# A change to a kernel

A Trainium2 kernel in raw Bass. Each change is traced through the code before it is run; then its result is given, and at the end why.

## The inputs

From the reference program:

~~~python
kernel_name = 'mk_seq_preln_d1_jaxref_r4_d8db09'
~~~

The reference program's inputs, by name, type and shape:

~~~text
L0_attn_x: float32 [8, 1024, 512]
L0_attn_W_to_kv: float32 [128, 512]
L0_attn_W_compress: float32 [64, 128]
L0_attn_ln_gamma: float32 [64]
L0_attn_ln_beta: float32 [64]
L0_attn_W_q_comp: float32 [64, 64]
L0_attn_W_kv_comp: float32 [128, 64]
L0_attn_W_comp2lat: float32 [128, 64]
L0_attn_W_out_res: float32 [512, 128]
L0_attn_b_out_res: float32 [512]
L0_ffn_W1: float32 [2048, 512]
L0_ffn_W2: float32 [512, 2048]
L0_ffn_W3: float32 [2048, 512]
~~~

## The kernel

This version passes the check below. Parts that the changes do not touch are left out, as marked.

~~~python
from collections import namedtuple
from contextlib import ExitStack
import numpy as np
import concourse.bass as bass
from concourse import mybir
F32 = mybir.dt.float32
F32R = mybir.dt.float32r
F16 = mybir.dt.float16
BF16 = mybir.dt.bfloat16
I32 = mybir.dt.int32
ALU = mybir.AluOpType
ACT = mybir.ActivationFunctionType
AX = mybir.AxisListType
NC = 16
NS = 8
NH = 16
NK = NS * NH
EPS = 1e-5
WTK, WCT, WQ, WK, WV, WCL, WOR, GB, BIAS, NSM = 0, 512, 576, 640, 704, 832, 896, 1408, 1410, 1922
HAD, IDN, IDD, MSK, ONE, ONE16, NCST = 0, 128, 256, 320, 576, 577, 578
SJ = (8, 9, 10, 11, 12, 13, 14, 15, 0, 1, 2, 3, 4, 5, 6, 7)
Tile = namedtuple("Tile", "S T O P E PT oh ol")
WFORM = (0, 4, 5, 1, 2, 6, 3)
XPLACE = ((0, 0), (0, 0), (0, 0), (0, 1), (1, 0), (1, 1), (0, 1), (1, 0))
XPART = (0, 1, 2, 3, 4, 5, 6, 6)
ODD = 42
TILE0 = 19
PLAIN = 3
NSLOT = 73
def slots(s, f):
    z = f - (4 if s == 0 else 3)
    return [(c, z - ODD * c) for c in range(2) if 0 <= z - ODD * c < NSLOT]
SCALE_AT = dict(zip((1, 8, 15, 22, 31, 38, 44, 50, 57, 63, 70, 77, 85, 93), range(2, NH)))
DOWN_AT = (1, 3, 4, 6)
QF = 4
P1, P6, P7, P4, P2, P5, P3 = range(7)
# ... lines 37 to 52 stand in the diff
def tile_no(a, t):
    return 4 * a + t + 1
def group_no(a, t, g):
    return 12 * (a // 2) + 4 * (a % 2) + t * (1 + a % 2) + g + 1
def groups(a):
    return 1 + a % 2
def part_no(a, t, g):
    return group_no(a, t, g) - 12
def pt_no(a, t):
    return 32 * (tile_no(a, t) - 8)
def tile_slot(a, t):
    return TILE0 + (6 + 2 * (a % 2)) * t
def end_slot(a):
    return tile_slot(a, 3) + 7
def gu_no(k, i):
    return 7 * k + i + 1
def xf_no(s, i):
    return 7 * s + i + 2 if s else (0, 4, 5, 1, 6, 3, 7, 2)[i] + 1
def t_no(s, i):
    return 4 * s + ({1: 1, 4: 2, 2: 3, 6: 4} if s else {1: 1, 2: 2, 4: 3, 6: 4})[i]
def wform_no(h, part):
    return 2 * h + part + 2
def sevens(k):
    return k
def xload_no(s, i):
    return 32 * ((3, 2, 2)[i % 3] * (s - 1) + i // 3 + 1)
def d_no(q, t):
    return 8 * q + t + 1
# ... lines 81 to 86 stand in the diff
def unit_no(q, u):
    return 14 * (q - QF) + u + 1
def form_no(q, i):
    return 7 * (q - QF) + i
def copy_no(q, u):
    return 8 * (q - QF) + COPIED.index(u) + 1
# ... lines 93 to 101 stand in the diff
    e = end_slot(a)
    return (e + 1, e + 2, e + 3, e + 4, e + 5, e + 6) if a % 2 else (62, 64, 65, 66, 70, 72)
class Waits:
    def __init__(self, engine):
        self.engine, self.known = engine, {}
    def wait_ge(self, sem, value):
        if self.known.get(sem, 0) < value:
            self.engine.wait_ge(sem, value)
            self.known[sem] = value
class Steps:
    def __init__(self, waits, sem):
        self.waits, self.sem, self.n = waits, sem, 0
    def mark(self, instruction):
        instruction.then_inc(self.sem, 1)
        self.n += 1
        return self.n
    def after(self, n):
        self.waits.wait_ge(self.sem, n)
def build_kernel(nc, x, xT, w13, w13t, w2, small, cst, tab, wscr, w2scr, w2tmp, w2f, out):
    with ExitStack() as ctx:
        def sb(name, shape, dt):
            return ctx.enter_context(nc.sbuf_tensor(name, shape, dt))
        class S:
# ... lines 125 to 136 left out
        SH = sb("SH", [128, 2, 512], F32)
        p5 = sb("p5", [128, 512], F32)
        tabs = sb("tabs", [128, 1024], F32)
        Q = sb("Q", [128, 512], F32R)
        Kh = sb("Kh", [128, 1024], F32R)
        Kl = sb("Kl", [128, 1024], F32R)
        V = sb("V", [128, 8, 128], F16)
# ... lines 144 to 182 left out
        hd = SH[:, 1, :]
# ... lines 184 to 187 left out
        SHO = w2s[:, 0:2048].bitcast(F32).rearrange("p (i c) -> p i c", i=2)
# ... lines 189 to 197 left out
        xs = (wsm[:, 0:512], half[:, 6144:7168].bitcast(F32), SH[:, 0, :], hd)
# ... lines 199 to 223 left out
        def conv_no(a, k):
            return tile_no(a, k) - 4 * PLAIN
        def latent_ready(a):
            return (a_c0, one(a)) if a < PLAIN else (v_c0, one(a) - PLAIN)
# ... lines 228 to 238 left out
        def xsrc(a, k):
# ... lines 240 to 245 left out
            return SH[:, k - 2, :] if a == 0 and k >= 2 else xraw[:, k % 2, :]
# ... lines 247 to 273 left out
            return xquarter(s, *XPLACE[i])
        def xpart(s, i, m):
            if s == 0:
                return XF[:, m, XPART[i], :].rearrange("p (t f c) -> p f t c", t=4, f=2)
            return staging(i, m).rearrange("p (t c) -> p t c", t=4)
        def staging(i, m):
            return ((Ph[:, :], Pl[:, :]), (PT[:, 0, :], PT[:, 1, :]),
                    tuple(PB[:, h * 512:(h + 1) * 512].bitcast(F16) for h in range(2)))[i % 3][m]
        def parts_taken(a, t):
            return (d_PT, pt_no(a, t) - 32) if pt_no(a, t) > 32 else (p_tr, group_no(1, 3, 1))
        def taken(a):
            return (v_pl, part_no(a, 3, groups(a) - 1)) if a > 1 else (p_tr, group_no(1, 3, 1))
        def sh(k):
            return SHO if k >= 4 * QF and k % 2 else SH
        def entry(q, kind, form):
            return PLACE_B[form] if kind else PLACE_A[form][q % 2]
        def part_of(q, kind, form, m):
            e = entry(q, kind, form)
            return HX[e - 16][m] if e >= 16 else HN[:, e, m, :]
        def parts_at(p, i, m):
            fs, q = SPLITS[i], p // 2
            if len(fs) == 1:
                return part_of(q, p % 2, fs[0], m)
# ... lines 297 to 303 stand in the diff
                return (p_d, d_no(q - 1 if kind else q - 2, 7))
            n = 0
            for f in SPLITS[i]:
                two = kind == 0 and PLACE_A[f][0] != PLACE_A[f][1]
                old = q - 2 if two else q - 1
                if old >= QF:
                    n = max(n, unit_no(old, 2 * HFORM.index(f) + 1))
            return (p_u, n) if n else (p_d, d_no(QF - 1, 7))
        def out_part(q, i, j, g):
            s = q // 4
            a = 2 * s + i
            r = home(a, 2 * g)
            rows2 = ring[:, r:r + 2, :] if r < 16 else WX[:, g * 1024:(g + 1) * 1024].rearrange("p (t c) -> p t c", t=2)
            return rows2[:, :, j * 256:(j + 1) * 256]
        def low_done(p, i):
            return (v_lo, low_no(p, i)) if i in (1, 2) else (g_lo, low_no(p, i))
        def emptied(q, u):
            return (a_T, copy_no(q, u)) if u in COPIED else (v_r, add_no(q, u))
        def cuts(w):
            return [(s, min(w, s + 512)) for s in range(0, w, 512)]
        d_small, d_cst, d_tab, d_had = sem("d_small"), sem("d_cst"), sem("d_tab"), sem("d_had")
        d_tmp, d_w2v = sem("d_tmp"), [sem(f"d_w2v{i}") for i in range(2)]
        d_w2 = [sem(f"d_w2{q}") for q in range(4)]
# ... lines 327 to 346 left out
        v_V, v_rk, v_yk, v_rq, v_xq, v_K, v_Q = (sem(f"v_{s}") for s in ("V", "rk", "yk", "rq", "xq", "K", "Q"))
# ... lines 348 to 350 left out
        v_t, v_xf = sem("v_t"), sem("v_xf")
        p_u, a_T, v_r, g_S, g_r, g_lo = sem("p_u"), sem("a_T"), sem("v_r"), sem("g_S"), sem("g_r"), sem("g_lo")
        d_wf, d_tld, d_tst = [sem(f"d_wf{i}") for i in range(3)], sem("d_tld"), sem("d_tst")
# ... lines 354 to 359 left out
        def _(sp):
# ... lines 361 to 374 left out
            def load_xT(a, k):
# ... lines 376 to 379 left out
                elif a == 3:
                    w.wait_ge(v_xf, xf_no(0, 6))
# ... lines 382 to 410 left out
            def load_raw(h):
                if h:
                    w.wait_ge(g_wm, 2 * h)
                sp.dma_start(RAW[:, :, :].rearrange("p f c -> p (f c)"), w13t[:, h, :]).then_inc(d_raw, 16)
            def store_forms(h):
                w.wait_ge(a_wh, wform_no(h, 1))
                w.wait_ge(v_wl, wform_no(h, 1))
                sp.dma_start(wscr[h], WS[:, h % 2].rearrange("p a b c -> p (a b c)")).then_inc(d_wst[h % 2], 16)
            def load_forms(k):
                h = k % NH
                if k < NH + 2:
                    w.wait_ge(d_wst[h % 2], 16 * 8)
                w.wait_ge(p_gu, gu_no(k - 2, 6))
                sp.dma_start(WS[:, h % 2].rearrange("p a b c -> p (a b c)"), wscr[h]).then_inc(d_wld[h % 2], 16)
            def store_w2(i):
                q = (2, 3, 0, 1)[i]
                w.wait_ge(v_w2, 4 * i + 4)
                sp.dma_start(w2scr[q], W2S[:, q % 2].rearrange("p a b c -> p (a b c)")).then_inc(d_w2st[q % 2], 16)
                for f, j, d in ((4, 0, 0), (5, 1, 0), (6, 1, 256)):
                    for r in range(2):
                        sp.dma_start(w2f[q, f].rearrange("p (r m d) -> p r m d", r=2, m=2)[:, r],
                                     W2S[:, q % 2, 2 * r + j, :, d:d + 256]).then_inc(d_w2st[q % 2], 16)
# ... lines 433 to 440 stand in the diff
            def store_sums(x):
                q, r = x // 2, x % 2
                w.wait_ge(v_tl, x + 1)
                sp.dma_start(w2f[q, 0:4].rearrange("f p (r c) -> p f r c", r=2)[:, :, r, :],
                             TP.rearrange("p (f c) -> p f c", f=4)).then_inc(d_tst, 16)
            def load_form2(n):
                q, i = QF + n // 7, n % 7
                if q < 8:
                    w.wait_ge(d_w2st[q % 2], 224)
                    w.wait_ge(d_tst, 16 * (2 * (q % 4) + 2))
                if n < 3:
                    w.wait_ge(p_d, d_no(QF - 2 if n < 2 else QF - 1, 7))
                else:
                    w.wait_ge(p_u, 2 * (n - 3) + 2)
                sp.dma_start(WR[n % 3].rearrange("p r m d -> p (r m d)"), w2f[q % 4, WFILE[i]]).then_inc(d_wf[n % 3], 16)
            def load_w2s(q):
                w.wait_ge(d_w2st[q % 2], 224)
                w.wait_ge(p_d, d_no(q - 2, 7))
                sp.dma_start(W2S[:, q % 2].rearrange("p a b c -> p (a b c)"), w2scr[q % 4]).then_inc(d_w2ld[q % 2], 16)
            def store(s, t):
                a = 2 * s + t // 4
                q = 4 * s + 3
# ... lines 463 to 475 left out
            def load_form(s, i):
                w.wait_ge(p_gu, gu_no(NH * s - 1, i))
                w.wait_ge(a_xf, xf_no(s, i))
                for m in range(2):
                    if m:
                        w.wait_ge(v_xf, xf_no(s, i))
                    sp.dma_start_transpose(XF[:, m, i, :].rearrange("p (b c) -> p b c", c=128), staging(i, m)).then_inc(d_XF[i % 3], 16)
            def attention(a, slot):
                for t in range(4):
                    if slot == tile_slot(a, t) + 2:
                        transposes(a, t, 0)
                    if slot == tile_slot(a, t) + 3:
# ... lines 488 to 531 left out
            for k in range(NK):
                s, h = divmod(k, NH)
                if h == NH - 1 and k + 1 < NK:
                    load_forms(k + 1)
                for j in range(7):
                    if s + 1 < NS:
                        for c, slot in slots(s, 7 * h + j):
# ... lines 539 to 556 left out
                    if j == FORMS_AT.get(h, 0) and h != NH - 1 and NH <= k + 1 < NK:
# ... lines 558 to 568 left out
                    if half_at(k, j) and half_at(k, j)[1] % 4 == 3:
                        n = form_no(half_at(k, j)[0], half_at(k, j)[1] // 4) + 3
                        if n < 7 * (NK // 4 - QF):
                            load_form2(n)
                    if s < 2 and f in TPREP[s]:
                        load_halves(TPREP[s][f])
                    if s < 2 and f - 7 in TPREP[s]:
                        store_sums(TPREP[s][f - 7])
# ... lines 577 to 585 left out
            for n in range(7 * (NK // 4 - QF) - 4, 7 * (NK // 4 - QF)):
# ... lines 587 to 593 left out
        def _(pe):
            w = Waits(pe)
            xfree = yfree = None
            def cproj(a, k):
# ... lines 598 to 606 left out
                xfree = (a_cT, one(a))
            def latent(a):
# ... lines 609 to 611 left out
                n = 64 if a < PLAIN else 128
                w.wait_ge(a_cT, one(a))
# ... lines 614 to 620 left out
            def values(a):
                nonlocal xfree
                b = banks(a)[0].bitcast(F16)
                w.wait_ge(v_V, one(a))
                w.wait_ge(a_small, 1)
                w.wait_ge(a_cT, one(a))
# ... lines 627 to 629 left out
            def proj(a):
                nonlocal xfree, yfree
                b0, b1 = banks(a)
                w.wait_ge(a_VT, one(a))
# ... lines 634 to 640 left out
                yfree, xfree = (v_yk, 2 * one(a)), (v_xq, 2 * one(a))
            def scores(a, t):
# ... lines 643 to 645 left out
                w.wait_ge(v_Q, one(a))
                w.wait_ge(a_k2, one(a))
                w.wait_ge(a_k3, one(a))
# ... lines 649 to 655 left out
                    pe.matmul(XY[:, s:e], q, Kh[:, s:e], start=True, stop=False)
                    m = pe.matmul(XY[:, s:e], q, Kl[:, s:e], start=False, stop=True)
                m.then_inc(p_sc, 1)
                xfree = (a_ex, tile_no(a, t))
                if W > 512:
                    yfree = (a_ex, tile_no(a, t))
            def pv(a, t):
                nonlocal xfree
                ns = 4 * (a % 2) + t + 1
                w.wait_ge(d_PT, pt_no(a, t))
                w.wait_ge(*xfree)
                for s in range(ns):
                    for h in range(2):
                        i = pe.matmul(X[:, 0:128], V[:, s, :], PT[:, h, s * 128:(s + 1) * 128],
                                      start=s == 0 and h == 0, stop=s == ns - 1 and h == 1)
                i.then_inc(p_pv, groups(a))
                xfree = (v_o, tile_no(a, t))
            def outp(a, t):
                nonlocal yfree
                w.wait_ge(v_o, tile_no(a, t))
                w.wait_ge(a_ol, tile_no(a, t))
                w.wait_ge(*yfree)
                pe.matmul(Y, oh[:, :], Mh[:, :], start=True, stop=False)
# ... lines 679 to 686 stand in the diff
                            cproj(a, k)
                if slot == 6:
                    latent(a)
                if slot == 13:
                    values(a)
                if slot == 14:
                    proj(a)
                for t in range(4):
                    at = slot - tile_slot(a, t)
                    if at == 0:
                        scores(a, t)
                    if at == 4 + groups(a):
                        pv(a, t)
                    if at == 5 + groups(a):
                        outp(a, t)
            def cproj1(a, k):
                nonlocal xfree
                b, _ = banks(a)
                w.wait_ge(*xT_loaded(a, k))
                w.wait_ge(a_wf, 1 if a < 2 else 2)
                if k == 0 and a == 1:
                    w.wait_ge(v_wp, 2)
                elif k == 0 and a:
                    w.wait_ge(*xfree)
                pe.matmul(b[0:64, :], (WcF if a < 2 else WcF2)[:, k, :], xsrc(a, k), start=k == 0, stop=k == 3).then_inc(p_cp, 1)
                xfree = (a_cT, one(a))
            def scores1(a, t):
                f, W = own(a, t), max(256, (4 * a + t + 1) * 128)
                q = Q[:, t * 128:(t + 1) * 128]
                w.wait_ge(v_Q, one(a))
                w.wait_ge(a_k2, one(a))
                w.wait_ge(a_k3, one(a))
# ... lines 719 to 733 left out
            def pv1(a, t, g):
# ... lines 735 to 737 left out
                w.wait_ge(v_V, one(a))
# ... lines 739 to 794 left out
            def product(k, i):
                s, h = divmod(k, NH)
                bank = PF[:, (k % 2, 3, k % 2, 1 - k % 2, k % 2, 2, k % 2)[i], :]
                if k == 1:
                    w.wait_ge(v_xf, xf_no(s, i))
# ... lines 800 to 823 left out
            def block_product(bank, f, i, first):
                w.wait_ge(v_xf, xf_no(0, i))
# ... lines 826 to 993 left out
            for k in range(NK):
                s, h = divmod(k, NH)
                for i in range(7):
# ... lines 997 to 1009 left out
                    if s + 1 < NS:
                        for c, slot in slots(s, f):
# ... lines 1012 to 1018 left out
            for v in range(28):
                unit(NK // 4 - 1, v // 2, v % 2)
        @block.scalar
        def _(ac):
# ... lines 1023 to 1028 left out
            def latent(a):
# ... lines 1030 to 1034 left out
                n = 64 if a < PLAIN else 128
                ac.activation(work(a)[2][0:n, :], banks(a)[0][0:n, :], ACT.Copy).then_inc(a_cT, 1)
            def latent2(a):
                w.wait_ge(p_ct, one(a))
# ... lines 1039 to 1041 left out
            def values(a):
                w.wait_ge(p_vt, one(a))
                if a > 1:
                    w.wait_ge(p_pj, one(a) - 1)
                    w.wait_ge(p_sc, tile_no(a - 1, 3))
                ac.activation(vt(a), banks(a)[0].bitcast(F16)[:, 0:512], ACT.Copy, scale=1.0 / 256).then_inc(a_VT, 1)
            def rope_k(a):
                pos = a % 2 * 512
                h = Kh[0:64, pos:pos + 512]
                w.wait_ge(v_rk, one(a))
# ... lines 1052 to 1055 left out
                w.wait_ge(a_kh, one(a))
                ac.activation(Kh[64:128, pos:pos + 512], h.bitcast(F32), ACT.Copy).then_inc(a_k2, 1)
            def keys_low(a):
                pos = a % 2 * 512
                w.wait_ge(v_K, one(a))
                ac.activation(Kl[0:64, pos:pos + 512], Kl[64:128, pos:pos + 512].bitcast(F32), ACT.Copy).then_inc(a_k3, 1)
            def rope_q(a):
                p = PB2 if a == 1 else PB
                w.wait_ge(v_rq, one(a))
# ... lines 1065 to 1067 left out
            def exps(a, t):
# ... lines 1069 to 1071 left out
                w.wait_ge(v_Q, one(a))
                ac.activation(PB[:, 0:width], XY[:, 0:width], ACT.Exp, bias=colt(T - 1, 0), scale=0.125,
# ... lines 1074 to 1081 left out
            def attention(a, slot):
                if slot < 4 and a >= PLAIN:
# ... lines 1084 to 1095 left out
                for t in range(4):
                    at = slot - tile_slot(a, t)
# ... lines 1098 to 1106 left out
            def exps1(a, t):
                f, width = own(a, t), (4 * a + t + 1) * 128
                w.wait_ge(v_mx, tile_no(a, t))
                w.wait_ge(v_Q, one(a))
                if a:
                    w.wait_ge(p_tr, before(t))
                ac.activation(f.E[:, 0:width], f.S[:, 0:width], ACT.Exp, bias=col1(a, t, 0), scale=0.125,
# ... lines 1114 to 1191 left out
            def silu(k, i):
                w.wait_ge(p_gu, gu_no(k, ((3, 5) if k else (2, 5))[i]))
                if k > 4 * QF + 1:
                    p = (k - 3) // 2 if k % 2 else (k - 2) // 2
                    if k % 2 == 0 and i:
                        w.wait_ge(g_S, sum_no(p, 3))
# ... lines 1198 to 1208 left out
            def high(k):
# ... lines 1210 to 1216 left out
                ac.activation(H[:, q % 2, k % 4, 0, :], SH[:, :, :].rearrange("p i c -> p (i c)"), ACT.Copy).then_inc(a_hi, 1)
            def parts_high(p, i):
                if i == 2:
                    w.wait_ge(v_hA, 2 * p + 2)
                    w.wait_ge(v_hE, 2 * p + 2)
                else:
                    w.wait_ge(g_S, sum_no(p, {0: 0, 1: 2, 3: 3}[i]))
                w.wait_ge(*parts_free(p, i))
                ac.activation(parts_at(p, i, 0), parts_from(p, i), ACT.Copy).then_inc(a_hi, 1)
            def take(q, u):
                n = copy_no(q, u)
                w.wait_ge(p_u, unit_no(q, u))
                if n > 2:
                    w.wait_ge(g_r, n - 2)
                ac.activation(TT[:, u % 2, :], PD[:, u % 2, :], ACT.Copy, scale=afs[:, 65:66]).then_inc(a_T, 1)
            def take_at(k, j):
                if done_at(k, j) and done_at(k, j)[1] in COPIED:
                    take(*done_at(k, j))
# ... lines 1235 to 1362 left out
            def fill(k, j):
                s, h = divmod(k, NH)
                f = 7 * h + j
                if s == 0 and f in SPLIT_FIRST:
                    split2(SPLIT_AT[f])
                if s + 1 < NS:
                    for c, slot in slots(s, f):
                        attention(2 * s + 2 + c, slot)
                if s == 0 and f in SCALE_AT:
                    scale_rows(SCALE_AT[f])
                if s == 0 and f in SPLIT_AT and f not in SPLIT_FIRST:
                    split2(SPLIT_AT[f])
                if s < 2 and f - 4 in TPREP[s]:
                    sums_high(TPREP[s][f - 4])
                if s + 1 < NS:
                    if f == 96:
                        tokens_high(s + 1, 0)
                    if f == 103:
                        tokens_high(s + 1, 1)
                    if f == 105:
                        tokens_high(s + 1, 2)
                    if f == 108:
                        tokens_high(s + 1, 3)
                    if f == 109:
                        tokens_high(s + 1, 4)
                    if f == 111:
                        tokens_high(s + 1, 5)
                if s and f == 1:
                    tokens_high(s, 6)
            for k in range(NK):
                s, h = divmod(k, NH)
                split = s == 0 and h < NH - 1
                if k and k % 4 == 0:
                    fill(k - 1, 6)
                if k:
                    copy_b(k)
                if k == 1:
                    tokens_high(0, 4)
                if k and k <= 4 * QF:
# ... lines 1402 to 1458 stand in the diff
            w = Waits(ve)
            sv = Steps(w, v_step)
            def newton(v, y, t, steps, k):
                for _ in range(steps):
                    sv.after(k)
                    k = sv.mark(ve.tensor_tensor(t, y, y, ALU.mult))
                    sv.after(k)
                    k = sv.mark(ve.tensor_tensor(t, t, v, ALU.mult))
                    sv.after(k)
                    k = sv.mark(ve.scalar_tensor_tensor(y, t, 1.5, y, ALU.add, ALU.mult))
                return k
            def guess(v, y, k):
                sv.after(k)
                k = sv.mark(ve.tensor_scalar(y.bitcast(I32), v.bitcast(I32), -0.5, 1597463007.0, ALU.mult, ALU.add))
                sv.mark(ve.tensor_scalar(v, v, -0.5, None, ALU.mult))
                return k
            def half_exponent(e, n, k):
                sv.after(k)
                k = sv.mark(ve.tensor_scalar(n, n, 1e-30, 1e30, ALU.max, ALU.min))
                sv.after(k)
                k = sv.mark(ve.tensor_scalar(e, n.bitcast(I32), 23, None, ALU.logical_shift_right))
                sv.after(k)
# ... lines 1481 to 1498 left out
            def latent_sum(a):
                c3 = work(a)[0].rearrange("p (t c) -> p t c", t=4)
                w.wait_ge(a_c0, one(a))
# ... lines 1502 to 1518 left out
            def norm1_parts(a):
# ... lines 1520 to 1532 left out
                ve.tensor_tensor(vl, cn, vh, ALU.subtract).then_inc(v_V, 1)
            def half_of(i):
                return slice(0, 64) if i else slice(64, 128)
            def rope(a, i):
                pos, p = a % 2 * 512, PB2 if a == 1 else PB
                bank, free = banks(a)[i], (v_xq, v_yk)[i]
                w.wait_ge(p_pj, one(a))
                w.wait_ge(v_V, one(a))
# ... lines 1541 to 1548 left out
            def rope_sum(a, i):
                b = PB2 if a == 1 else PB
                p = b[half_of(i), 0:512]
                w.wait_ge((v_xq, v_yk)[i], 2 * one(a))
                ve.tensor_tensor(p, p, b[half_of(i), 512:1024], ALU.add).then_inc((v_rq, v_rk)[i], 1)
            def rope_low(a, i):
# ... lines 1555 to 1558 left out
                if i:
                    w.wait_ge(a_kh, one(a))
                    ve.tensor_tensor(Kl[64:128, pos:pos + 512], p, Kh[0:64, pos:pos + 512].bitcast(F32), ALU.subtract).then_inc(v_K, 1)
                else:
                    w.wait_ge(a_qh, one(a))
# ... lines 1564 to 1593 left out
                ve.tensor_tensor(l[64:128, :], b[0:64, :], h[0:64, :].bitcast(F32), ALU.subtract).then_inc(v_o, 1)
            def outp(a, t):
                T, xt = tile_no(a, t), xrow(a, t)
                w.wait_ge(p_op, T)
                w.wait_ge(v_ri, T)
                w.wait_ge(g_bias, T)
                ve.scalar_tensor_tensor(xt, Y, colt(T - 1, 2), xt, ALU.mult, ALU.add).then_inc(v_x2, 1)
                w.wait_ge(v_x2, T)
                kept["x2"] = sv.mark(ve.bn_stats(st[:, 160 + 6 * t:166 + 6 * t], xt))
            def norm2(a):
                sv.after(kept["x2"])
                if a:
                    w.wait_ge(v_xs, 4 * a)
                for t in range(4):
                    k = sv.mark(ve.bn_aggr(st[:, 184 + 2 * t:186 + 2 * t], st[:, 160 + 6 * t:166 + 6 * t]))
                sv.after(k)
                var = st[:, 184:192].rearrange("p (t c) -> p t c", t=4)[:, :, 1]
                k = sv.mark(ve.tensor_scalar(st[:, 80:84], var, EPS, 2.0 ** -18, ALU.add, ALU.mult))
                kept["norm2"] = guess(st[:, 80:84], st[:, 84:88], k)
            def norm2_root(a):
                kept["norm2"] = newton(st[:, 80:84], st[:, 84:88], st[:, 88:92], 3, kept["norm2"])
            def xnorm(a, t):
                sv.after(kept["norm2"])
                w.wait_ge(v_xf, xf_no(a // 2 - 1, 6))
                if a in (2, 4):
                    w.wait_ge(d_tst, 32 * a)
                ve.tensor_scalar(XS[:, a % 2, t, :], xrow(a, t), st[:, 184 + 2 * t:185 + 2 * t], st[:, 84 + t:85 + t],
                                 ALU.subtract, ALU.mult).then_inc(v_xs, 1)
            kept = {}
            def attention(a, slot):
                if slot < 4 and a >= PLAIN:
                    conv(a, slot)
                if slot == 6 and a >= PLAIN:
                    latent_sum(a)
                if slot == 7:
                    kept["squares"] = squares(a)
                    xstats(a, (0, 1))
                if slot == 8:
                    kept["stats"] = xstats(a, (2, 3))
                if slot == 9:
                    norm1(a)
                if slot == 10:
                    norm1_root(a)
                if slot == 11:
                    norm1_parts(a)
                if slot == 14:
                    rope(a, 1)
                if slot == 15:
                    rope_sum(a, 1)
                    rope(a, 0)
                if slot == 16:
# ... lines 1645 to 1648 left out
                for t in range(4):
                    at = slot - tile_slot(a, t)
# ... lines 1651 to 1756 left out
            def tokens_low(s, i):
                w.wait_ge(a_xf, xf_no(s, i))
                if s == 0:
                    w.wait_ge(a_nm, norms_in(1, XPART[i]))
                ve.tensor_tensor(xpart(s, i, 1), xblock(s, i), xpart(s, i, 0), ALU.subtract).then_inc(v_xf, 1)
            def tokens_sum(s, i):
                w.wait_ge(v_xs if s else a_xn, tile_no(2 * s + 1, 3))
                w.wait_ge(v_t, t_no(s, i) - 1)
                w.wait_ge(v_xf, xf_no(s, {1: 0, 4: 0 if s else 7, 2: 1, 6: 3}[i]))
                b12, b22 = xquarter(s, 1, 0), xquarter(s, 1, 1)
                u, v = {1: (b12, xblock(s, 0)), 4: (b22, b12), 2: (b22, xblock(s, 1)), 6: (xblock(s, 3), xblock(s, 2))}[i]
                ve.tensor_tensor(xblock(s, i), u, v, ALU.subtract).then_inc(v_t, 1)
            def sum_c(k):
                w.wait_ge(p_gu, gu_no(k, 2))
                w.wait_ge(a_p5, sevens(k))
                w.wait_ge(a_sc2, k)
                ve.tensor_tensor(PF[:, 2, :], PF[:, k % 2, :], p5[:, :], ALU.add).then_inc(v_c, 1)
            def sum_e(k):
                w.wait_ge(p_gu, gu_no(k, 4))
                ve.tensor_tensor(PF[:, 3, :], PF[:, k % 2, :], p5[:, :], ALU.add).then_inc(v_e, 1)
            def hidden(k, i):
                if i:
                    w.wait_ge(a_sc2, k + 1)
                    if k:
                        w.wait_ge(v_e, sevens(k))
                    else:
                        w.wait_ge(p_gu, gu_no(k, 6))
                else:
                    w.wait_ge(a_sb, k + 1)
                    w.wait_ge(p_gu, gu_no(k, 6 if k else 3))
                h = k % NH
                o = sh(k)[:, i, :]
                ve.scalar_tensor_tensor(o, PF[:, (k % 2, 3)[i], :], afs[:, 16 + h:17 + h], o, ALU.mult,
# ... lines 1790 to 1796 stand in the diff
                r = out_part(q, i == P4, i == P3, g)
                w.wait_ge(p_u, unit_no(q, u))
                if i != P4:
                    w.wait_ge(g_r, copy_no(q, g if i == P2 else 2 + g))
                ve.scalar_tensor_tensor(r, PD[:, g, :].rearrange("p (t c) -> p t c", t=2), afs[:, 65:66], r, ALU.mult,
                                        ALU.add).then_inc(v_r, 1)
            def add_at(k, j):
                if done_at(k, j) and done_at(k, j)[1] in ADDED:
                    add_unit(*done_at(k, j))
            def sums_low(x):
                w.wait_ge(a_t, x + 1)
                ve.tensor_tensor(TOUT[:, :, 1, :], TF, TOUT[:, :, 0, :], ALU.subtract).then_inc(v_tl, 1)
            def low_part(k):
                q = k // 4
                w.wait_ge(a_hi, k + 1)
                w.wait_ge(v_hA, k + 1)
                w.wait_ge(v_hE, k + 1)
                ve.tensor_tensor(H[:, q % 2, k % 4, 1, :], SH[:, :, :].rearrange("p i c -> p (i c)"), H[:, q % 2, k % 4, 0, :],
                                 ALU.subtract).then_inc(v_lo, 1)
            def out_rows(q, t):
                if q < 0 or q >= QF:
                    return
                s = q // 4
# ... lines 1820 to 1938 left out
            def fill(k, j):
                s, h = divmod(k, NH)
                f = 7 * h + j
                if s == 0 and f == SUMS_AT:
                    scale2()
                if s == 0 and f in SPLIT_FIRST:
                    split2(SPLIT_AT[f])
                if s + 1 < NS:
                    for c, slot in slots(s, f):
                        attention(2 * s + 2 + c, slot)
                if s == 0:
                    if f == SUMS_AT - 2:
                        scales(4, NH)
                        factors(4, NH)
                        sums()
                    if f in SPLIT_AT and f not in SPLIT_FIRST:
                        split2(SPLIT_AT[f])
                if s < 2 and f - 5 in TPREP[s]:
                    sums_low(TPREP[s][f - 5])
                if s + 1 < NS:
                    if f == 97:
                        tokens_low(s + 1, 0)
                    if f == 102:
                        tokens_sum(s + 1, 1)
                    if f == 103:
                        tokens_sum(s + 1, 4)
                    if f == 104:
                        tokens_low(s + 1, 1)
                        tokens_sum(s + 1, 2)
                    if f == 106:
                        tokens_low(s + 1, 2)
                    if f == 109:
                        tokens_low(s + 1, 3)
                    if f == 110:
                        tokens_low(s + 1, 4)
                        tokens_sum(s + 1, 6)
                if s:
                    if f == 0:
                        tokens_low(s, 5)
                    if f == 2:
                        tokens_low(s, 6)
            for k in range(NK):
# ... lines 1981 to 1986 stand in the diff
                    tokens_low(0, 1)
                    tokens_sum(0, 2)
                if k == 1:
                    tokens_sum(0, 4)
# ... lines 1991 to 2014 stand in the diff
                if k == 1:
# ... lines 2016 to 2034 stand in the diff
        def _(gp):
            w = Waits(gp)
            def bias(a, ts):
                for t in ts:
                    w.wait_ge(v_bn, tile_no(a, t))
                    w.wait_ge(v_bb, 1)
                    gp.tensor_tensor(xrow(a, t), xrow(a, t), bb[:, :], ALU.add).then_inc(g_bias, 1)
            def diagonals(h):
                w.wait_ge(v_sc1, 1 if h < 4 else 2)
                w.wait_ge(d_cst, 16)
                w.wait_ge(p_wb, h)
                for i in range(2):
                    c = 128 + i * 16 + h
                    gp.tensor_scalar(dg[:, i * 128:(i + 1) * 128], idn, st[:, c:c + 1], None, ALU.mult).then_inc(g_dg, 1)
            def forms(h):
                w.wait_ge(a_sc, h + 1)
                w.wait_ge(d_raw, 16 * (h + 1))
                if h:
                    w.wait_ge(a_wh, wform_no(h - 1, 1))
                    w.wait_ge(v_wl, wform_no(h - 1, 1))
                for i in range(2):
                    u, v = (b[:, 2 * i:2 * i + 2, :].rearrange("p f (k c) -> p (f k) c", k=2) for b in (RAW, WF))
# ... lines 2057 to 2068 left out
            def form_sum(p, i):
                A, B = SH, SHO
# ... lines 2071 to 2079 left out
                elif i == 2:
                    w.wait_ge(g_S, sum_no(p, 1))
# ... lines 2082 to 2086 left out
                gp.tensor_tensor(o, a, b, op).then_inc(g_S, 1)
            def parts_low(p, i):
                w.wait_ge(a_hi, high_no(p, i))
                w.wait_ge(g_S, sum_no(p, i))
                gp.tensor_tensor(parts_at(p, i, 1), parts_from(p, i), parts_at(p, i, 0), ALU.subtract).then_inc(g_lo, 1)
            def row_add(q, u):
                i, g = u // 2, u % 2
                r = out_part(q, i in (P7, P5), i != P1, g)
                w.wait_ge(a_T, copy_no(q, u))
                if q % 4 == 0 and u < 6:
                    w.wait_ge(v_xs, tile_no(q // 2 + 1, 3))
                if i == P5:
                    w.wait_ge(g_r, copy_no(q, 4 + g))
                elif q > QF:
                    w.wait_ge(*{P1: (v_r, add_no(q - 1, 8 + g)), P6: (v_r, add_no(q - 1, 12 + g)), P7: (g_r, copy_no(q - 1, 10 + g))}[i])
                gp.tensor_tensor(r, r, TT[:, g, :].rearrange("p (t c) -> p t c", t=2), ALU.add).then_inc(g_r, 1)
            def halves_sum(x):
                w.wait_ge(d_tld, 16 * (x + 1))
                gp.tensor_tensor(TF.rearrange("p (j b) c -> p j (b c)", j=2), TSRC[:, :, 0, :], TSRC[:, :, 1, :], ALU.add).then_inc(g_t, 1)
                w.wait_ge(g_t, 4 * x + 1)
                gp.tensor_tensor(TF[:, 1, :], TF[:, 3, :], TF[:, 1, :], ALU.subtract).then_inc(g_t, 1)
                w.wait_ge(g_t, 4 * x + 2)
                gp.tensor_tensor(TF[:, 0, :], TF[:, 0, :], TF[:, 1, :], ALU.add).then_inc(g_t, 1)
                w.wait_ge(g_t, 4 * x + 3)
                gp.tensor_tensor(TF[:, 2:4, :], TF[:, 2:4, :], TF[:, 0, :].unsqueeze(1).broadcast_to([128, 2, 256]),
                                 ALU.subtract).then_inc(g_t, 1)
            def product_sums(k, j):
                before = done_at(k, j - 1) if j else done_at(k - 1, 6)
                if before and before[1] in COPIED:
# ... lines 2116 to 2124 stand in the diff
                    if j == 0:
                        if k == 4 * QF + 4:
# ... lines 2127 to 2138 stand in the diff
            bias(1, range(4))
            diagonals(0)
            diagonals(1)
            forms(0)
            forms(1)
            diagonals(2)
            for k in range(NK):
                s, h = divmod(k, NH)
                for j in range(7):
                    f = 7 * h + j
                    product_sums(k, j)
                    if s + 1 < NS:
                        for c, slot in slots(s, f):
                            attention(2 * s + 2 + c, slot)
                    if s < 2 and f - 2 in TPREP[s]:
                        halves_sum(TPREP[s][f - 2])
                    if s == 0:
                        if j == 0 and h < NH - 3:
                            diagonals(h + 3)
                        if j == 5 and h < NH - 2:
                            forms(h + 2)
            form_sum(NK // 2 - 1, 1)
            form_sum(NK // 2 - 1, 2)
            row_add(NK // 4 - 1, 0)
            form_sum(NK // 2 - 1, 3)
            row_add(NK // 4 - 1, 1)
            row_add(NK // 4 - 1, 2)
            parts_low(NK // 2 - 1, 3)
            for u in COPIED[3:]:
                row_add(NK // 4 - 1, u)
# ... lines 2169 to 2214 left out
~~~

## The check

Each version is built for the chip and then run in the instruction-level simulator with its race detector on. The run must end, and the outputs must be finite and agree with the reference within bounds. A version can fail by a data race, a semaphore race, a deadlock, NaN or inf, wrong values, a read of memory that it has not written, or a refusal by the build. The simulator fills memory that was never written with NaN and refuses most reads of bytes that still belong to an earlier tile.

## Change 1, to the kernel above

~~~diff
--- before.py
+++ after.py
@@ -37,16 +37,16 @@
 COPIED = (0, 1, 2, 3, 4, 5, 10, 11)
 ADDED = (6, 7, 8, 9, 12, 13)
 HFORM = ("A11", "S2", "S3", "A22", "A12", "S1", "S4")
-PLACE_A = {"A11": (0, 0), "S3": (1, 8), "S1": (2, 3), "S2": (4, 4), "A12": (5, 6), "A22": (7, 7), "S4": (16, 17)}
-PLACE_B = {"A11": 9, "S3": 10, "S1": 11, "S2": 12, "A12": 13, "A22": 14, "S4": 15}
-SPLITS = (("A11", "S3"), ("S1", "S2"), ("A12", "A22"), ("S4",))
+PLACE_A = {"A11": (0, 0), "S3": (1, 8), "S1": (2, 3), "S2": (4, 4), "A12": (16, 17), "A22": (7, 7), "S4": (5, 6)}
+PLACE_B = {"A11": 9, "S3": 10, "S1": 11, "S2": 12, "A12": 15, "A22": 14, "S4": 13}
+SPLITS = (("A11", "S3"), ("S1", "S2"), ("A12",), ("S4", "A22"))
 SPLIT_OF = {f: i for i, fs in enumerate(SPLITS) for f in fs}
 WFILE = (4, 0, 1, 2, 5, 3, 6)
-TPREP = ({33: 0, 42: 1, 51: 2, 60: 3}, {8: 4, 22: 5, 36: 6, 50: 7})
+TPREP = ({48: 0, 59: 1}, {8: 2, 18: 3, 28: 4, 38: 5, 48: 6, 58: 7})
 SPLIT_AT = {13 + i: i for i in range(16)}
 SPLIT_FIRST = (18, 19, 20, 21)
 SPLIT_END = {17: 0, 21: 1, 27: 2, 29: 3}
-FORMS_AT = {0: 2, 6: 2}
+FORMS_AT = {0: 1, 6: 2}
 SUMS_AT = 11
 def one(a):
     return a + 1
@@ -81,6 +81,9 @@
 def half_at(k, j):
     q = k // 4 - 1
     return None if q < QF or q >= NK // 4 - 1 else (q, 7 * (k % 4) + j)
+def low_at(k, j):
+    s, h = divmod(k, NH)
+    return s > 0 and any(slot == tile_slot(c, t) + 2 for c, slot in slots(s, 7 * h + j) for t in range(4))
 def done_at(k, j):
     v = half_at(k, j - 1) if j else half_at(k - 1, 6)
     return (v[0], v[1] // 2) if v and v[1] % 2 else None
@@ -93,9 +96,9 @@
 def add_no(q, u):
     return 6 * (q - QF) + ADDED.index(u) + 1
 def high_no(p, i):
-    return 16 + 4 * (p - 2 * QF) + i + 1
+    return 16 + 4 * (p - 2 * QF) + {0: 1, 2: 2, 1: 3, 3: 4}[i]
 def low_no(p, i):
-    return 2 * (p - 2 * QF) + {0: 1, 3: 2, 1: 17, 2: 18}[i]
+    return 2 * (p - 2 * QF) + {0: 1, 3: 2, 2: 17, 1: 18}[i]
 def sum_no(p, i):
     return 4 * (p - 2 * QF) + i + 1
 def norm2_slots(a):
@@ -297,7 +300,7 @@
             a, b = (entry(q, p % 2, f) for f in fs)
             return HN[:, a:b + 1:b - a, m, :]
         def parts_from(p, i):
-            return (SH[:, :, :], SH[:, :, :], SHO[:, :, :], SHO[:, 0, :])[i]
+            return (SH[:, :, :], SH[:, :, :], SHO[:, 0, :], SHO[:, :, :])[i]
         def parts_free(p, i):
             q, kind = p // 2, p % 2
             if q == QF:
@@ -433,8 +436,8 @@
             def load_halves(x):
                 q, r = x // 2, x % 2
                 w.wait_ge(d_w2st[q % 2], 224)
-                if x in (0, 4):
-                    w.wait_ge(v_xf, xf_no(x // 4, 6))
+                if x in (0, 2):
+                    w.wait_ge(v_xf, xf_no(x // 2, 6))
                 else:
                     w.wait_ge(d_tst, 16 * x)
                 sp.dma_start(TP, w2scr[q][:, r * 2048:(r + 1) * 2048]).then_inc(d_tld, 16)
@@ -679,8 +682,8 @@
                 pe.matmul(Y, ol[:, :], Ml[:, :], start=False, stop=True).then_inc(p_op, 1)
                 yfree = (v_x2, tile_no(a, t))
             def attention(a, slot):
-                if slot in (2, 5):
-                    for k in (0, 1) if slot == 2 else (2, 3):
+                if slot in (2 if a < PLAIN else 3, 5):
+                    for k in (2, 3) if slot == 5 else (0, 1):
                         if a < PLAIN:
                             cproj1(a, k)
                         else:
@@ -1402,57 +1405,55 @@
                     high(k - 1)
                 if k == 4 * QF + 4:
                     parts_high(k // 2 - 1, 0)
-                take_at(k, 0)
+                if k > 4 * QF + 1 and k % 2 == 0:
+                    parts_high(k // 2 - 1, 2)
+                take_at(k, 1)
                 fill(k, 0)
                 if k:
                     copy_p5(k)
                 if k == 1:
                     tokens_high(0, 6)
-                if k > 4 * QF + 2 and k % 2:
-                    parts_high((k - 3) // 2, 3)
-                take_at(k, 1)
+                take_at(k, 2)
                 fill(k, 1)
                 if k > 4 * QF + 1 and k % 2 == 0:
                     parts_high(k // 2 - 1, 1)
                 if k > 4 * QF and k % 2 and k != 4 * QF + 3:
                     parts_high(k // 2, 0)
-                take_at(k, 2)
-                if k > 4 * QF + 1 and k % 2 == 0:
-                    parts_high(k // 2 - 1, 2)
                 if split and k > 1:
                     forms_high(h + 1, 0)
                     forms_high(h + 1, 1)
+                take_at(k, 3)
                 fill(k, 2)
                 if k:
                     silu(k, 0)
-                take_at(k, 3)
+                take_at(k, 4)
                 fill(k, 3)
                 if k == 1:
                     forms_high(2, 0)
                     forms_high(2, 1)
-                take_at(k, 4)
+                take_at(k, 5)
                 fill(k, 4)
                 if k == 0:
                     norms(15, 0)
                 silu(k, 1)
-                take_at(k, 5)
+                take_at(k, 6)
                 fill(k, 5)
+                if k > 4 * QF + 1 and k % 2 == 0:
+                    parts_high(k // 2 - 1, 3)
                 if k == 0:
                     norms(15, 1)
                     norms(13, 0)
                     norms(13, 1)
                     tokens_high(0, 2)
                     norms(14, 0)
-                take_at(k, 6)
                 if k % 4 < 3:
                     fill(k, 6)
+            parts_high(NK // 2 - 1, 2)
             parts_high(NK // 2 - 1, 1)
             take(NK // 4 - 1, 0)
-            parts_high(NK // 2 - 1, 2)
             take(NK // 4 - 1, 1)
-            take(NK // 4 - 1, 2)
             parts_high(NK // 2 - 1, 3)
-            for u in COPIED[3:]:
+            for u in COPIED[2:]:
                 take(NK // 4 - 1, u)
         @block.vector
         def _(ve):
@@ -1790,7 +1791,6 @@
                                         ALU.mult).then_inc((v_hA, v_hE)[i], 1)
             def parts_low(p, i):
                 w.wait_ge(a_hi, high_no(p, i))
-                w.wait_ge(g_S, sum_no(p, 2))
                 ve.tensor_tensor(parts_at(p, i, 1), parts_from(p, i), parts_at(p, i, 0), ALU.subtract).then_inc(v_lo, 1)
             def add_unit(q, u):
                 i, g = u // 2, u % 2
@@ -1981,6 +1981,7 @@
                 s, h = divmod(k, NH)
                 if k > 1:
                     hidden(k - 1, 0)
+                    add_at(k, 0)
                     fill(k - 1, 6)
                 if k == 0:
                     hidden(0, 0)
@@ -1991,24 +1992,22 @@
                     tokens_low(0, 2)
                     tokens_low(0, 4)
                     tokens_sum(0, 6)
-                add_at(k, 0)
                 fill(k, 0)
                 if k and k <= 4 * QF:
                     low_part(k - 1)
-                add_at(k, 1)
+                if k > 4 * QF + 1 and k % 2 == 0:
+                    parts_low(k // 2 - 1, 2)
+                add_at(k, 2)
                 fill(k, 1)
                 if k:
                     sum_c(k)
                     out_rows((k - 1) // 4 - 1, 2 * ((k - 1) % 4) + 1)
                 if k > 4 * QF + 1 and k % 2 == 0:
                     parts_low(k // 2 - 1, 1)
-                add_at(k, 2)
                 fill(k, 2)
-                if k > 4 * QF + 1 and k % 2 == 0:
-                    parts_low(k // 2 - 1, 2)
                 if k and s == 0 and h < NH - 1:
                     forms_low(h + 1, 0)
-                add_at(k, 3)
+                add_at(k, 4)
                 fill(k, 3)
                 if k:
                     sum_e(k)
@@ -2016,19 +2015,21 @@
                     tokens_low(0, 6)
                 if k and s == 0 and h < NH - 1:
                     forms_low(h + 1, 1)
-                add_at(k, 4)
+                add_at(k, 5)
                 fill(k, 4)
                 out_rows(k // 4 - 1, 2 * (k % 4))
-                add_at(k, 5)
+                if low_at(k, 5):
+                    fill(k, 5)
                 hidden(k, 1)
-                fill(k, 5)
                 add_at(k, 6)
+                if not low_at(k, 5):
+                    fill(k, 5)
                 if k == 0:
                     fill(k, 6)
             hidden(NK - 1, 0)
             add_at(NK, 0)
+            parts_low(NK // 2 - 1, 2)
             parts_low(NK // 2 - 1, 1)
-            parts_low(NK // 2 - 1, 2)
             for u in ADDED:
                 add_unit(NK // 4 - 1, u)
         @block.gpsimd
@@ -2116,9 +2117,9 @@
                     row_add(*before)
                 if k > 4 * QF and k % 2:
                     if j == 0:
+                        if k > 4 * QF + 2:
+                            parts_low((k - 3) // 2, 3)
                         form_sum(k // 2, 0)
-                    if j == 1 and k > 4 * QF + 2:
-                        parts_low((k - 3) // 2, 3)
                     if j == 3 and k != 4 * QF + 3:
                         parts_low(k // 2, 0)
                 if k > 4 * QF + 1 and k % 2 == 0:
@@ -2127,12 +2128,12 @@
                             parts_low(k // 2 - 1, 0)
                         form_sum(k // 2 - 1, 1)
                         form_sum(k // 2 - 1, 2)
-                    if j == 3:
+                    if j == 2:
                         form_sum(k // 2 - 1, 3)
             def attention(a, slot):
-                if slot in (12, 13):
-                    w.wait_ge(v_V, one(a))
-                    bias(a, (2 * slot - 24, 2 * slot - 23))
+                for t in range(4):
+                    if slot == tile_slot(a, t) + 4:
+                        bias(a, (t,))
             w.wait_ge(v_V, one(0))
             bias(0, range(4))
             w.wait_ge(v_V, one(1))
~~~

### Trace

1. The hunks, in the diff's order.
   - Tables: `A12` moves to entries 16/17 and 15, `S4` to 5/6 and 13. `SPLITS` becomes (A12), (S4, A22). `TPREP` becomes 2 chunks in s=0 and 6 in s=1. `FORMS_AT[0]` goes from 2 to 1.
   - New `low_at`. `high_no` and `low_no` are renumbered, touching a_hi and v_lo.
   - `parts_from`: i=2 reads SHO[:,0], i=3 reads all of SHO.
   - `load_halves`: the first-chunk test is now x in (0, 2), touching v_xf, d_tst and TP.
   - PE `attention`: cproj k=0,1 moves to slot 3 for a >= PLAIN.
   - Scalar: takes move one fill earlier, and parts_high runs in the order 2, 1, 3.
   - Vector: the g_S wait leaves `parts_low`; add_at and parts_low move; fill(k,5) may precede hidden.
   - GpSimd: parts_low 3 moves to j=0, form_sum 3 to j=2. Bias becomes one tile per slot, without the v_V wait.

2. Entries. `parts_at` slices `HN[:, a:b + 1:b - a]`. For (S4, A22), even q gives 5:8:2 = 5,7; odd q gives 6:8:1 = 6,7; kind 1 gives 13:15:1 = 13,14. A12 alone goes to HX[0] or HX[1], or to HN 15. No entry is shared, and each order agrees with SHO[:,0] then SHO[:,1].

3. a_hi counts. For p=8, parts 0 runs at k=17, then 2, 1, 3 at k=18: values 17, 18, 19, 20. `high_no` gives the same. For p=9, part 0 is delayed to k=20 and precedes part 2, so 21 then 22. The tail p=63 runs 2, 1, 3. On v_lo, part 2 now precedes part 1, and 17 and 18 are swapped to match. On g_lo, 0 and 3 keep their order. The counts agree.

4. Does dropping `w.wait_ge(g_S, sum_no(p, 2))` expose SH to a race? `parts_low(p,1)` waits for `a_hi` at `high_no(p,1)`. That high part itself waited for `g_S` at `sum_no(p, 2)`, so the order is carried through ScalarE. For i=2, the high part waited on v_hA and v_hE. Closed.

5. Are any takes or adds lost? A pair ends at `7*(k%4)+j-1` odd. Copied units 0,1,2 fall at j=2,4,6 (k%4=0), units 3,4,5 at j=1,3,5 (k%4=1), units 10,11 at j=1,3 (k%4=3); j=0 is never needed. Added units 6,7,8,9 fall at j=0,2,4,6 (k%4=2), 12 at j=5 (k%4=3), 13 at the next j=0. The remaining calls 0,2,4,5,6 cover them. A take now stands before the fill of the preceding j. Whether the PE unit stands before that slot's attention is in omitted lines, so this stays unsettled.

6. Bias without v_V. `bias` still waits `v_bn` at `tile_no(a, t)` before altering xrow. Slots are 23,29,35,41 for even a and 23,31,39,47 for odd a, each before the PE's outp offset of 6 or 7. Order of g_bias: the odd chain starts 42 later, so the count stays monotonic.

7. The halves schedule, before the change. In s=0, TPREP had f=33,42,51,60. `store_sums` runs at f-7, that is f=40,49,58,67, and each adds 16 to `d_tst`: 64 by the end of s=0. In s=1 four more give 128.

8. Who relies on those counts? `xnorm` on VectorE reads:
   `if a in (2, 4): w.wait_ge(d_tst, 32 * a)`.
   For a=2 the wait is 64, four stores; for a=4 it is 128, eight stores. This line is not in the diff.

9. The schedule after the change. In s=0 only x=0 (f=48, store at 55) and x=1 (f=59, store at 66) run. `d_tst` reaches 32. Chunk x=2 is loaded at s=1, f=8 and stored at f=15; x=3 is stored at f=25. So 64 arrives only in s=1.

10. When does xnorm(2, t) run? VectorE's fill calls `attention(2 * s + 2 + c, slot)`, so a=2 belongs to s=0. `slots(0, f)` gives slot = f-4. `norm2_slots` for even a is (62, 64, 65, 66, 70, 72), so its calls lie at f=66 to 76, inside s=0's 112 steps. The exact call lines are omitted, but `tokens_low(1, 0)` at f=97 consumes those rows, hence xnorm(2, ·) precedes it on VectorE's queue.

11. Could SP run ahead and issue stores 2 and 3 while VectorE waits? `load_halves(2)` takes the changed branch: `w.wait_ge(v_xf, xf_no(1, 6))`, that is 7+6+2 = 15. The increments past s=0's eight come from `tokens_low(1, ·)`, the last at s=1 f=2 on VectorE, behind the blocked xnorm. `store_sums(2)` also needs `v_tl` 3 from VectorE's `sums_low(2)`, at s=1 f=13. Both sit behind the wait. VectorE waits for d_tst 64, SP's store 3 waits for VectorE: a cycle.

12. Could another increment supply the missing 32? The only printed one is the single `.then_inc(d_tst, 16)` in `store_sums`. `load_form2` asks at most 16*(2*3+2) = 128, which matches eight stores in all, so no extra increments are expected.

13. Remaining places. The a=4 wait of 128 is met in s=1 by the stores at f=15,25,35,45,55,65 if reached. For load x=2, the v_xf wait replaces the d_tst wait and leans on xnorm for the prior store. The slot 3 cproj only comes later than conv slots 0 and 1. `low_at` moves fill(k,5) ahead of hidden, keeping the slot order.

14. Weighing. The placement, numbering and removed-wait changes close on printed lines. The moved takes stay open on omitted lines. The moved TPREP schedule contradicts the unchanged `32 * a` wait on every schedule: VectorE stops at xnorm(2, 0) with d_tst at 32 of 64, and everything after it starves. The forecast is a deadlock.

Verdict before the run: it deadlocks (chance of passing: 4 in 100).

### Result

The version deadlocked.

~~~text
DeadlockException: Deadlock detected!
simulate(): machine quiescent with 8 timeline(s) still parked — deadlock:
  Core 0: ACT waits for DVE, DVE waits for SP, SP waits for ACT.
  Core 0: ACT is stuck at I-16181 (Activation, kernel.py:1084): v_oh (Sem220) is 12 and must be >= 13. DVE I-20695 (TensorCopy, kernel.py:1593) would add 1, but comes 4 instructions after I-20688, where DVE is stuck; 51 more instructions would add to it.
  Core 0: DVE is stuck at I-20688 (TensorScalarPtr, kernel.py:1621): d_tst (Sem241) is 32 and must be >= 64. SP I-367 (DMACopy, kernel.py:447) would add 16, but comes 63 instructions after I-266, where SP is stuck; 5 more instructions would add to it.
  Core 0: SP is stuck at I-266 (EventSemaphore, just before kernel.py:478): a_ph (Sem182) is 6 and must be >= 8. ACT I-16195 (Activation, kernel.py:1081) would add 1, but comes 10 instructions after I-16181, where ACT is stuck; 77 more instructions would add to it.
  Core 0: PE is stuck at I-2872 (EventSemaphore, just before kernel.py:681): v_o (Sem221) is 12 and must be >= 13. DVE I-20697 (TensorTensor, kernel.py:1595) would add 1, but comes 5 instructions after I-20688, where DVE is stuck; 51 more instructions would add to it.
  Core 0: PL is stuck at I-25845 (EventSemaphore, just before kernel.py:2059): a_wh (Sem190) is 23 and must be >= 25. ACT I-16184 (Activation, kernel.py:1164) would add 1, but comes 2 instructions after I-16181, where ACT is stuck; 9 more instructions would add to it.
~~~

## Trying a fix

Steps 8 to 11 found it: DVE at I-20688 holds `d_tst` at 32 and needs 64, the unchanged `32 * a` for `a == 2`. The new `TPREP` gives two stores before it, so a repair must ask 32 there and keep 128 for `a == 4`.

~~~diff
--- before.py
+++ after.py
@@ -1618,5 +1618,5 @@
                 w.wait_ge(v_xf, xf_no(a // 2 - 1, 6))
                 if a in (2, 4):
-                    w.wait_ge(d_tst, 32 * a)
+                    w.wait_ge(d_tst, 32 if a == 2 else 128)
                 ve.tensor_scalar(XS[:, a % 2, t, :], xrow(a, t), st[:, 184 + 2 * t:185 + 2 * t], st[:, 84 + t:85 + t],
                                  ALU.subtract, ALU.mult).then_inc(v_xs, 1)
~~~

The message shows `d_tst` already at 32, so `xnorm(2, t)` passes once both s=0 stores have landed, and chunk 2 loads only after `v_xf` 15. The last s=1 store, at f=65, still brings 128 for `a == 4`. `load_form2` asks 32, 64, 96 and 128, each after its stores. The risk is a second fault hidden behind the stop, chiefly the moved takes and the reordered parts, which rest on left-out lines. Chance of passing: 85 in 100.

The patched version passed the check.

The run confirms that the patched version ends without a deadlock or race and with values within bounds; the patched version was not run on a chip. The patch cures the fault: both waits still cover the stores issued before them, and no part of the change is given up. Which bytes the wait guards rests on left-out lines, those that place `TP` and `XS`. The moved takes and reordered parts passed together with the rest, so no run tested them alone. The other printed waits on `d_tst` need no change.

## Why change 1 failed

The deciding rule comes from the code: a semaphore wait needs increments that do not themselves lie behind it. Before the change the product of 32 and `a` matched the four chunks that the old table put in each sweep, and that match let the line pass. A chip would hang too; the Trainium skill's page on debugging hangs lists unsatisfiable semaphore waits as a cause.

The trace in hindsight. The forecast was right, and for the real cause. Steps 7 to 11 decided it, and their counts hold.

Step 11 closed the cycle at the later load and at `v_tl`. The message shows SP parked earlier, on `a_ph`, with ACT as the third party; both blocks lie behind the same DVE wait.

Step 10 inferred the place of the `xnorm` call, whose lines are left out, and the message settles that doubt. The open doubt of step 5, on takes ahead of a fill, is settled in the simulator by the patched version, which keeps those moves.

To carry over. When a change redistributes work between sweeps through a schedule table, recount every wait on the semaphore that the work raises, unchanged lines included. A constant such as `32 * a` may encode the old number of items per sweep.
